# A change to a kernel

A Trainium2 kernel in Tile for eight cores. Each change is traced through the code before it is run; then its result is given, and at the end why.

## The inputs

From the reference program:

~~~python
kernel_name = 'mk_early_fusion_d1_tok_img1024_r4_6f1664'
~~~

The reference program's inputs, by name, type and shape, before any split over the cores:

~~~text
x: bfloat16 [16, 512, 256, 4]
txt: bfloat16 [16, 128, 256]
L0_tok_weight: bfloat16 [256, 4]
L0_tok_weighted_sum: bfloat16 [256, 256]
L0_attn_Wq: bfloat16 [256, 256]
L0_attn_bq: bfloat16 [256]
L0_attn_Wk: bfloat16 [256, 256]
L0_attn_bk: bfloat16 [256]
L0_attn_Wv: bfloat16 [256, 256]
L0_attn_bv: bfloat16 [256]
L0_attn_Wo: bfloat16 [256, 256]
L0_attn_bo: bfloat16 [256]
L0_ffn_sim_matrix: bfloat16 [256, 16]
L0_ffn_gates: bfloat16 [16]
L0_ffn_q_proj: bfloat16 [16, 256, 128]
L0_ffn_k_proj: bfloat16 [16, 256, 128]
L0_ffn_v_proj: bfloat16 [16, 256, 128]
L0_ffn_o_proj: bfloat16 [16, 128, 256]
~~~

## The kernel

This version passes the check below.

~~~python
import numpy as np
from concourse import bass, mybir
from concourse.libnrt import PhysicalAddress, get_dma_mask_from_physical, logical_to_physical_core_id
from concourse.masks import make_identity
ACT = mybir.ActivationFunctionType
OP = mybir.AluOpType
AX = mybir.AxisListType
F32 = mybir.dt.float32
BF = mybir.dt.bfloat16
CORES = ("core_a", "core_b", "hbm")
NB = 2
NT = 5
P = 128
def input_shard_spec():
    return {"x": (CORES, None, None, None), "txt": (CORES, None, None)}
def kernel(tc, ins, outs):
    nc = tc.nc
    out = outs[0]
    x, txt = ins["x"], ins["txt"]
    recv = nc.dram_tensor("recv", [8 * NB, NT * P, 256], BF)
    wdr = nc.dram_tensor("wdr", [NB * NT, 16 * P], BF)
    with tc.sbuf_pool(name="const", bufs=1) as cp, tc.sbuf_pool(name="work", bufs=2) as wp, \
            tc.psum_pool(name="ps", bufs=2) as pp:
        def two_k(name):
            return wp.tile([P, 1024], BF, name=name, tag="pT", bufs=13)
        def four_k(name):
            return wp.tile([P, 2048], BF, name=name, tag="wb", bufs=7)
        def bank2():
            return pp.tile([P, 2, 512], F32, tag="s", name="s")
        def acc():
            return pp.tile([P, 512], F32, tag="acc", name="acc", bufs=1)
        def mbank():
            return pp.tile([P, 512], F32, tag="m", name="m", bufs=2)
        def tbank(shape, dt=BF):
            return pp.tile(shape, dt, tag="t", name="t", bufs=1)
        xs = {(b, t): two_k(f"x{b}{t}") for b in range(NB) for t in range(4)}
        txts = cp.tile([P, NB, 256], BF, name="txts")
        stage = four_k("stage")
        ws_n = stage[:, 0:512].rearrange("p (h i) -> p h i", h=2)
        wbc = stage[:, 512:1536]
        wnat = four_k("wnat")
        wn = {n: wnat[:, 512 * i:512 * i + 512].rearrange("p (h i) -> p h i", h=2) for i, n in enumerate("qkvo")}
        def load_x(b, t):
            nc.sync.dma_start(out=xs[b, t][:], in_=x[b, t * P:(t + 1) * P, :, :].rearrange("p i d -> p (i d)"))
        def load_w(n):
            nc.scalar.dma_start(out=wn[n], in_=ins[f"L0_attn_W{n}"][:, :].rearrange("(h p) i -> p h i", p=P))
        ident = cp.tile([P, P], BF, name="ident")
        make_identity(nc, ident[:])
        nc.sync.dma_start(out=ws_n, in_=ins["L0_tok_weighted_sum"][:, :].rearrange("(h p) i -> p h i", p=P))
        nc.scalar.dma_start(out=wbc, in_=ins["L0_tok_weight"][:, :].rearrange("o d -> (o d)").partition_broadcast(P))
        load_x(0, 0)
        load_w("o")
        load_x(0, 1)
        bv = cp.tile([P, 2], BF, name="bv")
        nc.scalar.dma_start(out=bv[:], in_=ins["L0_attn_bv"][:].rearrange("(h p) -> p h", p=P))
        bo = cp.tile([P, 256], BF, name="bo")
        nc.scalar.dma_start(out=bo[:], in_=ins["L0_attn_bo"][:].partition_broadcast(P))
        load_x(0, 2)
        nc.scalar.dma_start(out=txts[:], in_=txt[:, :, :].rearrange("b p c -> p b c"))
        load_x(0, 3)
        for n in "qkv":
            load_w(n)
        brow = wp.tile([P, 8, P], BF, name="brow", tag="xw", bufs=5)[0:1, :, :].rearrange("p a c -> p (a c)").rearrange("p (n h d) -> p n h d", n=2, d=32)
        nc.vector.memset(brow[:, 0, :, :], 0.0)
        nc.vector.memset(brow[:, 1, :, :], 1.0)
        for n in range(2):
            nc.sync.dma_start(out=brow[:, n, :, 0:16], in_=ins["L0_attn_b" + "qk"[n]][:].rearrange("(o h d) -> o h d", o=1, d=16))
        for t in range(4):
            load_x(1, t)
        sim = cp.tile([P, 2, 16], BF, name="sim")
        nc.sync.dma_start(out=sim[:], in_=ins["L0_ffn_sim_matrix"][:, :].rearrange("(p h) e -> p h e", p=P))
        gt = cp.tile([P, 16], BF, name="gt")
        nc.sync.dma_start(out=gt[:], in_=ins["L0_ffn_gates"][:].partition_broadcast(P))
        wq, wk, wv = (cp.tile([P, 16, 2, 128], BF, name=f"moe_{n}") for n in "qkv")
        wo = cp.tile([P, 16, 256], BF, name="moe_o")
        for n, w in (("q", wq), ("k", wk), ("v", wv)):
            nc.sync.dma_start(out=w[:], in_=ins[f"L0_ffn_{n}_proj"][:, :, :].rearrange("e (p h) c -> p e h c", p=P))
        nc.sync.dma_start(out=wo[:], in_=ins["L0_ffn_o_proj"][:, :, :].rearrange("e h c -> h e c"))
        onesf = cp.tile([P, P], F32, name="onesf")
        nc.vector.memset(onesf[:], 1.0)
        mj = cp.tile([P, 4], F32, name="mj")
        nc.vector.memset(mj[:], 0.0)
        for j in range(4):
            nc.vector.memset(mj[32 * j:32 * j + 32, j:j + 1], 1.0)
        mhalf = cp.tile([P, 16], F32, name="mhalf")
        nc.gpsimd.memset(mhalf[:], -0.5)
        io16 = cp.tile([P, 16], F32, name="io16")
        nc.gpsimd.iota(io16[:], pattern=[[1, 16]], base=0, channel_multiplier=0, allow_small_or_imprecise_dtypes=True)
        warm = pp.tile([P, 512], F32, tag="acc", name="warm", bufs=1)
        wsrc = two_k("wsrc")
        nc.vector.memset(wsrc[:, 0:512], 0.0)
        for _ in range(16):
            nc.tensor.matmul(warm[:], lhsT=wsrc[:, 0:P], rhs=wsrc[:, 0:512], start=True, stop=True)
        def transposed(src, dst_view, eng):
            ps = tbank([P, 2, 2, P])
            for ch in range(2):
                for oh in range(2):
                    nc.tensor.transpose(ps[:, ch, oh, :], src[:, oh, ch * P:(ch + 1) * P], ident[:])
            eng(dst_view, ps)
        wc = four_k("wc")[:].rearrange("p (a d o) -> p a d o", a=2, d=4)
        wsT = cp.tile([P, 2, 256], BF, name="wsT")
        transposed(ws_n, wsT, lambda d, ps: nc.vector.tensor_copy(d[:], ps[:].rearrange("p a b c -> p a (b c)")))
        wbv = wbc.rearrange("p (o d) -> p d o", d=4)
        for ih in range(2):
            for d in range(4):
                nc.vector.tensor_mul(wc[:, ih, d, :], wsT[:, ih, :], wbv[:, d, :])
        wqkT = [cp.tile([P, 2, 16, 32], BF, name=f"w{n}T") for n in "qk"]
        for w in wqkT:
            nc.vector.memset(w[:, :, :, 16:32], 0.0)
        wvT = cp.tile([P, 2, 256], BF, name="wvT")
        woT = cp.tile([P, 2, 256], BF, name="woT")
        bqkf = cp.tile([P, 2, 4], F32, name="bqkf")
        b2 = cp.tile([P, 256], F32, name="b2")
        simf = cp.tile([P, 2, 16], F32, name="simf")
        sn = cp.tile([P, 2, 16], BF, name="sn")
        snn = cp.tile([P, 16], F32, name="snn")
        sig = cp.tile([P, 16], F32, name="sig")
        hb = cp.tile([P, NB, NT, 256], F32, name="hb")
        xn1T = cp.tile([P, NB, 2, NT * P], BF, name="xn1T")
        qkT = cp.tile([P, NB, 2, 4, NT * P], BF, name="qkT")
        qT, kT = (qkT[:, :, n, :, :] for n in range(2))
        v = cp.tile([P, NB, NT, 16, 17], BF, name="v")
        nc.gpsimd.memset(v[:, :, :, :, 16:17], 1.0)
        neg = cp.tile([P, P], F32, name="neg")
        nc.gpsimd.memset(neg[:], 0.0)
        nc.gpsimd.affine_select(out=neg[:], in_=neg[:], compare_op=OP.is_ge, fill=-1e30, base=0, pattern=[[-1, P]], channel_multiplier=1)
        h2 = cp.tile([P, NB, NT, 256], F32, name="h2")
        sums = cp.tile([P, NB, NT, 16], F32, name="sums")
        fq = cp.tile([P, NB, NT * P], BF, name="fq")
        fk = cp.tile([P, NB, NT * P], BF, name="fk")
        fv = cp.tile([P, NB, NT, P], BF, name="fv")
        outs_sb = cp.tile([P, NB, NT, 256], BF, name="outs_sb")
        redoing = [False]
        def wt_(shape, dt, name, bufs=2):
            if redoing[0]:
                return wp.tile(shape, dt, name=name + "_r", bufs=1)
            return wp.tile(shape, dt, name=name, bufs=bufs)
        def norm_tile(src, dst, norm=False):
            st = wt_([P, 6], F32, name="st", bufs=4)
            mv = wt_([P, 2], F32, name="mv", bufs=4)
            va = wt_([P, 2], F32, name="va", bufs=4)
            rs = wt_([P, 2], F32, name="rs", bufs=4)
            nc.vector.bn_stats(st[:], src)
            nc.vector.bn_aggr(mv[:], st[:])
            n = 1 + norm
            nc.vector.tensor_scalar(va[:, 0:1], mv[:, 1:2], 1e-5, None, op0=OP.add)
            if norm:
                nc.vector.tensor_scalar(va[:, 1:2], mv[:, 1:2], 256.0, 1e-36, op0=OP.mult, op1=OP.max)
            nc.gpsimd.tensor_tensor(rs[:, 0:n], va[:, 0:n], mhalf[:, 0:n], op=OP.pow)
            nc.vector.tensor_scalar(dst, src, mv[:, 0:1], rs[:, 0:1], op0=OP.subtract, op1=OP.mult)
            if norm:
                rn = wt_([P, 1], F32, name="rn", bufs=4)
                nc.vector.tensor_scalar(rn[:], rs[:, 1:2], va[:, 0:1], rs[:, 0:1], op0=OP.mult, op1=OP.mult)
                nc.vector.tensor_scalar(rn[:], rn[:], 1e12, None, op0=OP.min)
                return rn
        now = [0.0]
        done = {}
        free = {"s": [0.0, 0.0], "acc": [0.0], "t": [0.0], "m": [0.0, 0.0], "pT": [0.0] * 5, "wb": [0.0] * 4}
        act = [0.0]
        dve = [0.0]
        def mm(out_, lhsT, rhs, start, stop):
            n = 1
            for d in rhs.shape[1:]:
                n *= d
            nc.tensor.matmul(out_, lhsT=lhsT, rhs=rhs, start=start, stop=stop)
            now[0] += max(n, 64) / 1950.0 + 0.003
        def tp(out_, in_):
            nc.tensor.transpose(out_, in_, ident[:])
            now[0] += P / 1950.0 + 0.003
        def take(tag):
            free[tag].sort()
            return free[tag].pop(0)
        def give(tag, after=0.0, n=1):
            free[tag] += [now[0] + after] * n
        def on_act(cost):
            act[0] = max(act[0], now[0] + 0.25) + cost
            return act[0] - now[0]
        def on_dve(cost, start=0.2):
            dve[0] = max(dve[0], now[0] + start) + cost
            return dve[0] - now[0] + 0.1
        def ready_at(w):
            t = 0.0
            for item in w:
                if isinstance(item, float):
                    t = max(t, item)
                elif isinstance(item, tuple) or item == "prep":
                    if item not in done:
                        return None
                    t = max(t, done[item])
                else:
                    if not free[item]:
                        return None
                    t = max(t, min(free[item]))
            return t
        def run(procs):
            procs = [[g, ()] for g in procs]
            while procs:
                best, first = None, None
                for p in procs:
                    t = ready_at(p[1])
                    if t is None:
                        continue
                    if t <= now[0]:
                        best = p
                        break
                    if first is None or t < first:
                        first = t
                if best is None:
                    assert first is not None, [p[1] for p in procs]
                    now[0] = first
                    continue
                try:
                    best[1] = tuple(next(best[0]))
                except StopIteration:
                    procs.remove(best)
        def after(us):
            return now[0] + us
        def prep():
            for n, dst in (("o", woT), ("q", wqkT[0]), ("k", wqkT[1]), ("v", wvT)):
                yield ["m"]
                take("m")
                ps = mbank()[:].bitcast(BF)[:, 0:512].rearrange("p (a b c) -> p a b c", a=2, b=2)
                for ch in range(2):
                    for oh in range(2):
                        tp(ps[:, ch, oh, :], wn[n][:, oh, ch * P:(ch + 1) * P])
                for ch in range(2):
                    if n in "qk":
                        nc.scalar.copy(dst[:, ch, :, 0:16], ps[:, ch, :, :].rearrange("p a (h d) -> p (a h) d", d=16))
                    else:
                        nc.scalar.copy(dst[:, ch, :], ps[:, ch, :, :].rearrange("p a c -> p (a c)"))
                give("m", on_act(0.5))
                if n == "o":
                    yield ["acc", act[0] + 0.1]
                    take("acc")
                    ps = acc()
                    for ch in range(2):
                        mm(ps[:, 0:256], bv[:, ch:ch + 1].to_broadcast([P, P]), woT[:, ch, :], ch == 0, ch == 1)
                    nc.vector.tensor_add(b2[:], ps[:, 0:256], bo[:])
                    done[("b2",)] = now[0]
                    give("acc", on_dve(0.35))
                    yield ["acc"]
                    take("acc")
                    ps = acc()
                    for n in range(2):
                        for g in range(4):
                            mm(ps[:, 4 * n + g:4 * n + g + 1], brow[0:1, n, 4 * g:4 * g + 4, :].rearrange("p a c -> p (a c)"),
                               brow[0:1, 1, 0, 31:32], True, True)
                    nc.vector.tensor_copy(bqkf[:].rearrange("p a b -> p (a b)"), ps[:, 0:8])
                    give("acc", on_dve(0.1))
            done["prep"] = after(on_act(0.0))
        def prep_router():
            nc.vector.tensor_mul(simf[:], sim[:], sim[:])
            yield ["acc"]
            take("acc")
            ps = acc()
            for ch in range(2):
                mm(ps[:, 0:16], onesf[:], simf[:, ch, :], ch == 0, ch == 1)
            nc.vector.tensor_scalar(snn[:], ps[:, 0:16], 1e-24, None, op0=OP.max)
            give("acc", on_dve(0.1))
            nc.gpsimd.tensor_tensor(snn[:], snn[:], mhalf[:], op=OP.pow)
            nc.vector.tensor_mul(sn[:], sim[:], snn[:].unsqueeze(1).to_broadcast([P, 2, 16]))
            nc.scalar.activation(sig[:], gt[:], ACT.Tanh, scale=0.5)
            nc.vector.tensor_scalar(sig[:], sig[:], 0.5, 0.5, op0=OP.mult, op1=OP.add)
            done[("router",)] = after(4.0)
        def tok(b, t):
            if t < 4:
                tag = "t" if b else "s"
                yield [tag]
                take(tag)
                pt = tbank([P, 8, P])[:] if b else pp.tile([P, 2048], BF, tag="s", name="sx")[:, 0:1024].rearrange("p (a c) -> p a c", a=8)
                xv = xs[b, t][:].rearrange("p (h i d) -> p h d i", h=2, d=4)
                for ih in range(2):
                    for d in range(4):
                        tp(pt[:, ih * 4 + d, :], xv[:, ih, d, :])
                xT = wp.tile([P, 8, P], BF, name="xT", tag="xw", bufs=5)
                nc.scalar.copy(xT[:, 0:4, :], pt[:, 0:4, :])
                nc.vector.tensor_copy(xT[:, 4:8, :], pt[:, 4:8, :])
                lat = max(on_act(0.5), on_dve(0.35))
                give(tag, lat)
                give("pT")
                yield ["m", after(lat), ("b2",)]
                take("m")
                ph = mbank()
                for k in range(8):
                    mm(ph[:, 0:256], xT[:, k, :], wc[:, k // 4, k % 4, :], k == 0, k == 7)
                h = ph[:, 0:256]
            else:
                yield [("b2",)]
                h = txts[:, b, :]
            xn = wp.tile([P, 256], BF, name="xn1", bufs=4)
            norm_tile(h, xn[:])
            on_dve(0.5)
            dve[0] += 0.5
            lat = on_dve(0.5) + 0.4
            nc.vector.tensor_add(hb[:, b, t, :], h, b2[:])
            if t < 4:
                give("m", on_dve(0.35))
            yield ["t", after(lat)]
            take("t")
            pt = tbank([P, 2, P])
            for ch in range(2):
                tp(pt[:, ch, :], xn[:, ch * P:(ch + 1) * P])
            nc.scalar.copy(xn1T[:, b, :, t * P:(t + 1) * P], pt[:])
            lat = on_act(0.3)
            give("t", lat)
            done["tok", b, t] = after(lat)
            if b == 1 and all(("tok", b, i) in done for i in range(NT)):
                give("wb")
        def qkv(b):
            yield ["prep"] + [("tok", b, t) for t in range(NT)]
            for n in range(2):
                for g in range(4):
                    yield ["s"]
                    take("s")
                    ps = bank2()
                    pf = ps[:].rearrange("p a c -> p (a c)")
                    for lo, hi in ((0, 512), (512, 640)):
                        for ch in range(2):
                            mm(pf[:, lo:hi], wqkT[n][:, ch, 4 * g:4 * g + 4, :].rearrange("p a c -> p (a c)"), xn1T[:, b, ch, lo:hi], ch == 0, ch == 1)
                    dst = (qT, kT)[n][:, b, g, :]
                    nc.scalar.activation(dst, pf[:, 0:640], ACT.Identity, bias=bqkf[:, n, g:g + 1])
                    lat = on_act(0.7)
                    give("s", lat)
            for t in range(NT):
                yield ["m"]
                take("m")
                ps = mbank()
                for ch in range(2):
                    mm(ps[:, 0:256], xn1T[:, b, ch, t * P:(t + 1) * P], wvT[:, ch, :], ch == 0, ch == 1)
                nc.vector.tensor_copy(v[:, b, t, :, 0:16], ps[:, 0:256].rearrange("p (h d) -> p h d", d=16))
                give("m", on_dve(0.35))
            done["q", b] = after(0.8)
        def true_max(b):
            for qt in range(NT):
                nk = (qt + 1) * P
                mx = wp.tile([P, 4, 4, 32], BF, name="mx", bufs=1)
                nc.vector.memset(mx[:], 0.0)
                for h in range(16):
                    g, j = h // 4, h % 4
                    qh = wp.tile([P, P], BF, name="qh")
                    nc.vector.tensor_scalar(qh[:], qT[:, b, g, qt * P:nk], mj[:, j:j + 1], None, op0=OP.mult)
                    ps = bank2()
                    pf = ps[:].rearrange("p a c -> p (a c)")
                    for lo, hi in ((0, min(nk, 512)), (512, nk)):
                        if lo < hi:
                            nc.tensor.matmul(pf[:, lo:hi], lhsT=qh[:], rhs=kT[:, b, g, lo:hi], start=True, stop=True)
                    nc.vector.tensor_add(pf[:, nk - P:nk], pf[:, nk - P:nk], neg[:])
                    nc.vector.tensor_reduce(mx[:, g, j, 16:17], pf[:, 0:nk], axis=AX.X, op=OP.max, negate=True)
                pt = tbank([P, 4, P])
                for g in range(4):
                    nc.tensor.transpose(pt[:, g, :], mx[:, g, :, :].rearrange("p a c -> p (a c)"), ident[:])
                nc.vector.tensor_add(qT[:, b, :, qt * P:nk], qT[:, b, :, qt * P:nk], pt[:])
        def checked(b):
            yield [("sum", b, t) for t in range(NT)] + ["acc"]
            take("acc")
            ps = acc()
            mn = wp.tile([P, 2], F32, name="mn")
            ok = wp.tile([P, 1], F32, name="ok")
            sm = sums[:, b, :, :].rearrange("p t h -> p (t h)")
            nc.vector.tensor_reduce(mn[:, 0:1], sm, axis=AX.X, op=OP.max)
            nc.vector.tensor_reduce(mn[:, 1:2], sm, axis=AX.X, op=OP.min)
            nc.vector.tensor_scalar(ok[:], mn[:, 0:1], 1e30, None, op0=OP.is_lt)
            nc.vector.scalar_tensor_tensor(ok[:], in0=mn[:, 1:2], scalar=1e-30, in1=ok[:], op0=OP.is_gt, op1=OP.mult)
            mm(ps[:, 0:1], onesf[:], ok[:], True, True)
            fl = wp.tile([P, 1], mybir.dt.int32, name="fl")
            nc.vector.tensor_scalar(fl[:], ps[:, 0:1], P - 0.5, None, op0=OP.is_gt)
            give("acc", 2.0)
            yield [after(2.0), ("proj", b), "acc"]
            safe = nc.values_load(fl[0:1, 0:1], min_val=0, max_val=1)
            with tc.If(safe < 1):
                keep = now[0], act[0], dve[0], dict(free), dict(done)
                now[0] = act[0] = dve[0] = 0.0
                free.update({"s": [0.0, 0.0], "acc": [0.0], "t": [0.0], "m": [0.0, 0.0], "pT": [0.0] * 5, "wb": [0.0] * NT})
                for k in [k for k in done if len(k) > 2 and k[1] == b and k[0] in ("exp", "w", "sum")]:
                    del done[k]
                redoing[0] = True
                true_max(b)
                run([scores(b)] + [chain(b, t) for t in range(NT)])
                run([moe(b)])
                redoing[0] = False
                now[0], act[0], dve[0], old, olddone = keep
                free.update(old)
                done.clear()
                done.update(olddone)
            done["moe", b] = after(0.3)
        pT = {}
        def scores(b):
            yield [("q", b)]
            for qt in range(NT):
                qz = wp.tile([P, 4, 4, P], BF, name="qz", bufs=2)
                for j in range(4):
                    nc.vector.tensor_scalar(qz[:, :, j, :], qT[:, b, :, qt * P:(qt + 1) * P], mj[:, j:j + 1], None, op0=OP.mult)
                lat = on_dve(1.1)
                if qt == 0:
                    yield [after(lat)]
                units = [(kt, gp) for kt in reversed(range(qt + 1)) for gp in range(2)]
                if redoing[0]:
                    units.sort(key=lambda u: u[1])
                for kt, gp in units:
                    yield ["s", "pT"]
                    take("s")
                    take("pT")
                    ps = bank2()
                    for gg in range(2):
                        g = 2 * gp + gg
                        mm(ps[:, gg, :], kT[:, b, g, kt * P:(kt + 1) * P], qz[:, g, :, :].rearrange("p j q -> p (j q)"), True, True)
                    dst = (wp.tile([P, 1024], BF, name="pTr", tag="xw", bufs=5) if redoing[0] else two_k("pT"))[:]
                    pT[b, qt, gp, kt] = dst.rearrange("p (g j q) -> p g j q", g=2, j=4)
                    nc.scalar.activation(dst, ps[:].rearrange("p a c -> p (a c)"), ACT.Exp, scale=0.25)
                    if kt == qt:
                        nc.gpsimd.affine_select(out=dst, in_=dst, compare_op=OP.is_ge, fill=0.0, base=0,
                                                pattern=[[0, 8], [1, P]], channel_multiplier=-1)
                    give("s", on_act(0.91) + 0.1)
                    if kt == (qt if redoing[0] and qt == 0 else 0):
                        done["exp", b, qt, gp] = act[0] + (1.3 if qt == 0 else 0.2)
        wb = {}
        xT2 = {}
        def chain(b, t):
            yield [("exp", b, t, 0), "acc"]
            take("acc")
            po = acc()
            pv = po[:, 0:272].rearrange("p (h d) -> p h d", d=17)
            for h in range(16):
                for kt in range(t + 1):
                    mm(pv[:, h, :], pT[b, t, h // 8, kt][:, h // 4 % 2, h % 4, :], v[:, b, kt, h, :], kt == 0, kt == t)
                if h % 8 == 7:
                    give("pT", 0.1, t + 1)
                if h % 4 == 3 and h < 15:
                    yield [("exp", b, t, 1)] if h == 7 else []
            rc = wt_([P, 16, 1], F32, name="rc")
            nc.vector.reciprocal(rc[:], pv[:, :, 16:17])
            nc.vector.tensor_copy(sums[:, b, t, :].unsqueeze(2), pv[:, :, 16:17])
            done["sum", b, t] = after(0.8)
            at = wt_([P, 256], BF, name="at")
            nc.vector.tensor_mul(at[:].rearrange("p (h d) -> p h d", d=16), pv[:, :, 0:16], rc[:].to_broadcast([P, 16, 16]))
            lat = on_dve(0.5)
            give("acc", lat)
            yield [after(lat), "t"]
            take("t")
            pt = tbank([P, 2, P])
            for ch in range(2):
                tp(pt[:, ch, :], at[:, ch * P:(ch + 1) * P])
            aT = wt_([P, 2, P], BF, name="aT")
            nc.vector.tensor_copy(aT[:], pt[:])
            lat = on_dve(0.2)
            give("t", lat)
            yield [after(lat), "acc"]
            take("acc")
            ph = acc()
            for ch in range(2):
                mm(ph[:, 0:256], aT[:, ch, :], woT[:, ch, :], ch == 0, ch == 1)
            nc.vector.tensor_add(h2[:, b, t, :], ph[:, 0:256], hb[:, b, t, :])
            give("acc", on_dve(0.35))
            xn = wt_([P, 256], BF, name="xn2")
            n2 = norm_tile(h2[:, b, t, :], xn[:], norm=True)
            on_dve(0.6)
            yield [after(on_dve(0.6, 2.0)), "t"]
            take("t")
            pt = tbank([P, 2, P])
            xv = xn[:].rearrange("p (c h) -> p h c", h=2)
            for ch in range(2):
                tp(pt[:, ch, :], xv[:, ch, :])
            xT = xT2[b, t] = xT2[b, t] if redoing[0] else wp.tile([P, 2, P], BF, name="xn2T", bufs=10)
            nc.vector.tensor_copy(xT[:], pt[:])
            lat = on_dve(0.2)
            give("t", lat)
            yield [after(lat), "acc", ("router",)]
            take("acc")
            pl = acc()
            for ch in range(2):
                mm(pl[:, 0:16], xT[:, ch, :], sn[:, ch, :], ch == 0, ch == 1)
            lg = wt_([P, 16], F32, name="lg")
            nc.vector.scalar_tensor_tensor(lg[:], in0=pl[:, 0:16], scalar=n2[:], in1=sig[:], op0=OP.mult, op1=OP.subtract)
            give("acc", on_dve(0.15))
            m8 = wt_([P, 8], F32, name="m8")
            i8 = wt_([P, 8], mybir.dt.uint32, name="i8")
            nc.vector.max_with_indices(m8[:], i8[:], lg[:])
            ie = wt_([P, 2], F32, name="ie")
            nc.vector.tensor_copy(ie[:], i8[:, 0:2])
            fb = wt_([P, 16], F32, name="fb")
            f2 = wt_([P, 16], F32, name="f2")
            nc.vector.tensor_scalar(f2[:], io16[:], ie[:, 1:2], None, op0=OP.is_equal)
            nc.vector.scalar_tensor_tensor(fb[:], in0=io16[:], scalar=ie[:, 0:1], in1=f2[:], op0=OP.is_equal, op1=OP.add)
            ia = wt_([P, 1], F32, name="ia")
            nc.vector.tensor_scalar(ia[:], m8[:, 0:1], 0.0, None, op0=OP.is_le)
            mk = wt_([P, 16], F32, name="mk")
            nc.vector.tensor_scalar(mk[:], lg[:], 0.0, None, op0=OP.is_gt)
            nc.vector.scalar_tensor_tensor(mk[:], in0=fb[:], scalar=ia[:], in1=mk[:], op0=OP.mult, op1=OP.add)
            gm = wt_([P, 1], F32, name="gm")
            nc.vector.tensor_scalar(gm[:], m8[:, 0:1], 0.0, -1.0, op0=OP.max, op1=OP.mult)
            nc.vector.tensor_scalar(lg[:], lg[:], 0.0, None, op0=OP.max)
            nc.scalar.activation(lg[:], lg[:], ACT.Exp, bias=gm[:])
            ws = wt_([P, 1], F32, name="ws")
            we = wt_([P, 16], F32, name="we")
            nc.vector.scalar_tensor_tensor(we[:], in0=lg[:], scalar=1.0, in1=mk[:], op0=OP.mult, op1=OP.mult, accum_out=ws[:])
            nc.vector.reciprocal(ws[:], ws[:])
            wbf = wt_([P, 16], BF, name="wbf", bufs=10)
            nc.vector.tensor_scalar(wbf[:], we[:], ws[:], None, op0=OP.mult)
            on_dve(1.0)
            yield [after(on_dve(0.3, 2.8) + 0.3), "t", "wb"]
            take("t")
            take("wb")
            pw = tbank([16, P])
            tp(pw[:], wbf[:])
            wt = wt_([16, P], BF, name="wt")
            nc.vector.tensor_copy(wt[:], pw[:])
            give("t", on_dve(0.15))
            i = b * NT + t
            nc.sync.dma_start(out=wdr[i, :].rearrange("(e t) -> e t", e=16), in_=wt[:])
            w = wb[b, t] = wb[b, t] if redoing[0] else four_k("wb")[:].rearrange("p (e t) -> p e t", e=16)
            nc.sync.dma_start(out=w.rearrange("p e t -> p (e t)"), in_=wdr[i, :].partition_broadcast(P))
            done["w", b, t] = after(8.5)
        def moe(b):
            if b and not redoing[0]:
                yield [("moe", 0)]
            for t in range(NT):
                yield [("w", b, t)]
                w = wb[b, t]
                xT = xT2[b, t]
                xw = []
                for i in range(4):
                    xw.append(wp.tile([P, 4, 2, P], BF, name="xw", bufs=5))
                    (nc.gpsimd if i == 3 else nc.vector).tensor_mul(xw[i][:], xT[:].unsqueeze(1).to_broadcast([P, 4, 2, P]), w[:, 4 * i:4 * i + 4, :].unsqueeze(2).to_broadcast([P, 4, 2, P]))
                yield [after(on_dve(1.8))]
                for n, wt in enumerate((wq, wk, wv)):
                    yield ["m"]
                    take("m")
                    ps = mbank()
                    for i in range(32):
                        if i % 8 == 0 and i:
                            yield []
                        a, m = wt[:, i // 2, i % 2, :], xw[i // 8][:, i // 2 % 4, i % 2, :]
                        if n == 2:
                            a, m = m, a
                        mm(ps[:, 0:P], a, m, i == 0, i == 31)
                    dst = fv[:, b, t, :] if n == 2 else (fq, fk)[n][:, b, t * P:(t + 1) * P]
                    nc.scalar.copy(dst, ps[:, 0:P])
                    give("m", 0.6)
            done["proj", b] = after(0.6)
        sc = float(1.0 / np.sqrt(128.0))
        def ffn(b, t):
            yield [("moe", b), "s"]
            take("s")
            ps = bank2()
            pf = ps[:].rearrange("p a c -> p (a c)")
            for lo, hi in ((0, 512), (512, 640)):
                mm(pf[:, lo:hi], fq[:, b, t * P:(t + 1) * P], fk[:, b, lo:hi], True, True)
            m = wp.tile([P, 1], F32, name="fm")
            nc.vector.tensor_reduce(m[:], pf[:, 0:640], axis=AX.X, op=OP.max)
            nc.vector.tensor_scalar(m[:], m[:], -sc, None, op0=OP.mult)
            pr = wp.tile([P, 640], BF, name="pr")
            rsum = wp.tile([P, 1], F32, name="rsum", bufs=4)
            nc.scalar.activation(pr[:], pf[:, 0:640], ACT.Exp, scale=sc, bias=m[:], accum_out=rsum[:])
            nc.vector.reciprocal(rsum[:], rsum[:])
            lat = on_dve(0.8) + 0.9
            give("s", lat)
            yield [after(lat + 0.1), "t"]
            take("t")
            pt = tbank([P, NT, P])
            for kt in range(NT):
                tp(pt[:, kt, :], pr[:, kt * P:(kt + 1) * P])
            fpT = wp.tile([P, NT, P], BF, name="fpT")
            nc.scalar.copy(fpT[:], pt[:])
            give("t", 1.1)
            yield [after(1.2), "acc"]
            take("acc")
            po = acc()
            for kt in range(NT):
                mm(po[:, 0:P], fv[:, b, kt, :], fpT[:, kt, :], kt == 0, kt == NT - 1)
            oT = wp.tile([P, P], BF, name="oT")
            nc.scalar.copy(oT[:], po[:, 0:P])
            give("acc", 0.6)
            ow = []
            for i in range(2):
                ow.append(wp.tile([P, 8, P], BF, name="ow", bufs=3))
                (nc.gpsimd if i else nc.vector).tensor_mul(ow[i][:], oT[:].unsqueeze(1).to_broadcast([P, 8, P]), wb[b, t][:, 8 * i:8 * i + 8, :])
            give("wb", 2.0)
            on_dve(0.6, 0.6)
            yield [after(2.0), "m"]
            take("m")
            pe = mbank()
            for e in range(16):
                mm(pe[:, 0:256], ow[e // 8][:, e % 8, :], wo[:, e, :], e == 0, e == 15)
                if e % 4 == 3 and e < 15:
                    yield []
            nc.vector.scalar_tensor_tensor(outs_sb[:, b, t, :], in0=pe[:, 0:256], scalar=rsum[:], in1=h2[:, b, t, :], op0=OP.mult, op1=OP.add)
            give("m", 0.8)
            nc.sync.dma_start(out=out[b, t * P:(t + 1) * P, :], in_=outs_sb[:, b, t, :])
            done["out", b, t] = now[0]
        def routes(arm, r):
            base = arm.logical - arm.logical % 8
            dst = logical_to_physical_core_id(base, arm.node_id_4)
            mask = get_dma_mask_from_physical(logical_to_physical_core_id(base + r, arm.node_id_4), dst)
            return [i for i in range(16) if mask >> i & 1][:4], PhysicalAddress.from_phys(dst, node_id=arm.node_id_4)
        def send(c, s, b, t0, t1):
            for arm in tc.SwitchCoreId([mybir.EngineType.Pool], n=128):
                r = arm.logical % 8
                if r:
                    eng, pa = routes(arm, r)
                    c.remote_dma(recv[r * NB + b, t0 * P:t1 * P, :].rearrange("(t p) c -> p t c", p=P),
                                 outs_sb[:, b, t0:t1, :], remote_sem=c.sems[s], pid=pa.pnc, routing_id=pa.rid,
                                 dma_engine_mask=sum(1 << i for i in eng))
                elif s == 0:
                    c.wait_entry_barrier(synchronizes=[recv[:, :, :]])
        def collect(c, pieces):
            for arm in tc.SwitchCoreId([mybir.EngineType.Pool, mybir.EngineType.SP], n=128):
                for s, b, t0, t1 in pieces if arm.logical % 8 == 0 else ():
                    c.wait_inc(c.sems[s], sum(len(routes(arm, r)[0]) for r in range(1, 8)), acquire=[recv[:, :, :]])
                    tok = slice(t0 * P, t1 * P)
                    nc.sync.dma_start(out=out[:, :, :].rearrange("(r b) t c -> r b t c", b=NB)[1:8, b, tok, :],
                                      in_=recv[:, :, :].rearrange("(r b) t c -> r b t c", b=NB)[1:8, b, tok, :])
        def sends(c, s_, b, t0, t1):
            yield [("out", b, t) for t in range(t0, t1)]
            send(c, s_, b, t0, t1)
            done["sent", s_] = after(6.0)
        def collects(c, pieces):
            yield [("sent", p[0]) for p in pieces]
            collect(c, pieces)
        with tc.collective(replica_groups=[list(range(8))], sems=5, shared_outs=[recv[:, :, :]]) as c:
            with tc.manual_schedule(engines={mybir.EngineType.PE}):
                procs = [tok(0, t) for t in (0, 1, 2, 3, 4)] + [prep(), qkv(0), scores(0)]
                procs += [tok(1, t) for t in range(NT)] + [qkv(1), prep_router(), scores(1)]
                procs += [chain(b, t) for b in range(NB) for t in range(NT)]
                procs += [checked(0), moe(0)] + [ffn(0, t) for t in range(NT)] + [sends(c, 0, 0, 0, NT), checked(1), moe(1), collects(c, [(0, 0, 0, NT)])]
                procs += [ffn(1, t) for t in range(NT)]
                procs += [sends(c, t, 1, 0 if t == 1 else t, t + 1) for t in range(1, NT)]
                run(procs)
            collect(c, [(t, 1, 0 if t == 1 else t, t + 1) for t in range(1, NT)])
~~~

## The check

Each version is built for the chip and then run in the instruction-level simulator with its race detector on. The run must end, and the outputs must be finite and agree with the reference within bounds. A version can fail by a data race, a semaphore race, a deadlock, NaN or inf, wrong values, a read of memory that it has not written, or a refusal by the build. The simulator fills memory that was never written with NaN and refuses most reads of bytes that still belong to an earlier tile. Tile gives a tile its slot at its first write; tiles of one tag take their slots in the order in which the code first writes them, while other ready work may be reordered; a deadlock over slots is found when the kernel is built.

## Change 1, to the kernel above

~~~diff
--- before.py
+++ after.py
@@ -135,18 +135,21 @@
             if redoing[0]:
                 return wp.tile(shape, dt, name=name + "_r", bufs=1)
             return wp.tile(shape, dt, name=name, bufs=bufs)
-        def norm_tile(src, dst, norm=False):
+        def norm_stats(src, norm=False):
             st = wt_([P, 6], F32, name="st", bufs=4)
             mv = wt_([P, 2], F32, name="mv", bufs=4)
             va = wt_([P, 2], F32, name="va", bufs=4)
             rs = wt_([P, 2], F32, name="rs", bufs=4)
             nc.vector.bn_stats(st[:], src)
             nc.vector.bn_aggr(mv[:], st[:])
-            n = 1 + norm
             nc.vector.tensor_scalar(va[:, 0:1], mv[:, 1:2], 1e-5, None, op0=OP.add)
             if norm:
                 nc.vector.tensor_scalar(va[:, 1:2], mv[:, 1:2], 256.0, 1e-36, op0=OP.mult, op1=OP.max)
+            n = 1 + norm
             nc.gpsimd.tensor_tensor(rs[:, 0:n], va[:, 0:n], mhalf[:, 0:n], op=OP.pow)
+            return mv, va, rs
+        def norm_apply(src, dst, stats, norm=False):
+            mv, va, rs = stats
             nc.vector.tensor_scalar(dst, src, mv[:, 0:1], rs[:, 0:1], op0=OP.subtract, op1=OP.mult)
             if norm:
                 rn = wt_([P, 1], F32, name="rn", bufs=4)
@@ -288,10 +291,10 @@
                 yield [("b2",)]
                 h = txts[:, b, :]
             xn = wp.tile([P, 256], BF, name="xn1", bufs=4)
-            norm_tile(h, xn[:])
-            on_dve(0.5)
-            dve[0] += 0.5
-            lat = on_dve(0.5) + 0.4
+            stats = norm_stats(h)
+            yield [after(on_dve(0.55) + 0.8)]
+            norm_apply(h, xn[:], stats)
+            lat = on_dve(0.5, 0.0) + 0.1
             nc.vector.tensor_add(hb[:, b, t, :], h, b2[:])
             if t < 4:
                 give("m", on_dve(0.35))
@@ -416,7 +419,7 @@
         wb = {}
         xT2 = {}
         def chain(b, t):
-            yield [("exp", b, t, 0), "acc"]
+            yield [("exp", b, t, 0), "acc"] + ([("w", b, t - 1)] if redoing[0] and t else [])
             take("acc")
             po = acc()
             pv = po[:, 0:272].rearrange("p (h d) -> p h d", d=17)
@@ -452,9 +455,10 @@
             nc.vector.tensor_add(h2[:, b, t, :], ph[:, 0:256], hb[:, b, t, :])
             give("acc", on_dve(0.35))
             xn = wt_([P, 256], BF, name="xn2")
-            n2 = norm_tile(h2[:, b, t, :], xn[:], norm=True)
-            on_dve(0.6)
-            yield [after(on_dve(0.6, 2.0)), "t"]
+            stats = norm_stats(h2[:, b, t, :], norm=True)
+            yield [after(on_dve(0.65) + 0.9)]
+            n2 = norm_apply(h2[:, b, t, :], xn[:], stats, norm=True)
+            yield [after(on_dve(0.6, 0.0) + 0.1), "t"]
             take("t")
             pt = tbank([P, 2, P])
             xv = xn[:].rearrange("p (c h) -> p h c", h=2)
@@ -489,15 +493,16 @@
             gm = wt_([P, 1], F32, name="gm")
             nc.vector.tensor_scalar(gm[:], m8[:, 0:1], 0.0, -1.0, op0=OP.max, op1=OP.mult)
             nc.vector.tensor_scalar(lg[:], lg[:], 0.0, None, op0=OP.max)
+            yield [after(on_dve(1.1) + 0.1)]
             nc.scalar.activation(lg[:], lg[:], ACT.Exp, bias=gm[:])
+            yield [after(on_act(0.2) + 0.15)]
             ws = wt_([P, 1], F32, name="ws")
             we = wt_([P, 16], F32, name="we")
             nc.vector.scalar_tensor_tensor(we[:], in0=lg[:], scalar=1.0, in1=mk[:], op0=OP.mult, op1=OP.mult, accum_out=ws[:])
             nc.vector.reciprocal(ws[:], ws[:])
             wbf = wt_([P, 16], BF, name="wbf", bufs=10)
             nc.vector.tensor_scalar(wbf[:], we[:], ws[:], None, op0=OP.mult)
-            on_dve(1.0)
-            yield [after(on_dve(0.3, 2.8) + 0.3), "t", "wb"]
+            yield [after(on_dve(0.5, 0.0) + 0.1), "t", "wb"]
             take("t")
             take("wb")
             pw = tbank([16, P])
@@ -510,6 +515,7 @@
             w = wb[b, t] = wb[b, t] if redoing[0] else four_k("wb")[:].rearrange("p (e t) -> p e t", e=16)
             nc.sync.dma_start(out=w.rearrange("p e t -> p (e t)"), in_=wdr[i, :].partition_broadcast(P))
             done["w", b, t] = after(8.5)
+        sc = float(1.0 / np.sqrt(128.0))
         def moe(b):
             if b and not redoing[0]:
                 yield [("moe", 0)]
@@ -534,10 +540,12 @@
                             a, m = m, a
                         mm(ps[:, 0:P], a, m, i == 0, i == 31)
                     dst = fv[:, b, t, :] if n == 2 else (fq, fk)[n][:, b, t * P:(t + 1) * P]
-                    nc.scalar.copy(dst, ps[:, 0:P])
-                    give("m", 0.6)
+                    if n == 0:
+                        nc.scalar.activation(dst, ps[:, 0:P], ACT.Copy, scale=sc)
+                    else:
+                        nc.scalar.copy(dst, ps[:, 0:P])
+                    give("m", on_act(0.2))
             done["proj", b] = after(0.6)
-        sc = float(1.0 / np.sqrt(128.0))
         def ffn(b, t):
             yield [("moe", b), "s"]
             take("s")
@@ -545,14 +553,13 @@
             pf = ps[:].rearrange("p a c -> p (a c)")
             for lo, hi in ((0, 512), (512, 640)):
                 mm(pf[:, lo:hi], fq[:, b, t * P:(t + 1) * P], fk[:, b, lo:hi], True, True)
-            m = wp.tile([P, 1], F32, name="fm")
-            nc.vector.tensor_reduce(m[:], pf[:, 0:640], axis=AX.X, op=OP.max)
-            nc.vector.tensor_scalar(m[:], m[:], -sc, None, op0=OP.mult)
+            m = wp.tile([P, 1], F32, name="fm", bufs=4)
+            nc.vector.tensor_reduce(m[:], pf[:, 0:640], axis=AX.X, op=OP.max, negate=True)
             pr = wp.tile([P, 640], BF, name="pr")
             rsum = wp.tile([P, 1], F32, name="rsum", bufs=4)
-            nc.scalar.activation(pr[:], pf[:, 0:640], ACT.Exp, scale=sc, bias=m[:], accum_out=rsum[:])
-            nc.vector.reciprocal(rsum[:], rsum[:])
-            lat = on_dve(0.8) + 0.9
+            yield [after(on_dve(0.75) + 0.1)]
+            nc.scalar.activation(pr[:], pf[:, 0:640], ACT.Exp, bias=m[:], accum_out=rsum[:])
+            lat = on_act(0.75)
             give("s", lat)
             yield [after(lat + 0.1), "t"]
             take("t")
@@ -561,30 +568,34 @@
                 tp(pt[:, kt, :], pr[:, kt * P:(kt + 1) * P])
             fpT = wp.tile([P, NT, P], BF, name="fpT")
             nc.scalar.copy(fpT[:], pt[:])
-            give("t", 1.1)
-            yield [after(1.2), "acc"]
+            lat = on_act(0.65)
+            give("t", lat)
+            yield [after(lat + 0.1), "acc"]
             take("acc")
             po = acc()
             for kt in range(NT):
                 mm(po[:, 0:P], fv[:, b, kt, :], fpT[:, kt, :], kt == 0, kt == NT - 1)
             oT = wp.tile([P, P], BF, name="oT")
             nc.scalar.copy(oT[:], po[:, 0:P])
-            give("acc", 0.6)
+            lat = on_act(0.2)
+            give("acc", lat)
+            yield [after(lat + 0.05)]
             ow = []
             for i in range(2):
                 ow.append(wp.tile([P, 8, P], BF, name="ow", bufs=3))
                 (nc.gpsimd if i else nc.vector).tensor_mul(ow[i][:], oT[:].unsqueeze(1).to_broadcast([P, 8, P]), wb[b, t][:, 8 * i:8 * i + 8, :])
             give("wb", 2.0)
-            on_dve(0.6, 0.6)
-            yield [after(2.0), "m"]
+            on_dve(0.6)
+            yield [after(0.9), "m"]
             take("m")
             pe = mbank()
             for e in range(16):
                 mm(pe[:, 0:256], ow[e // 8][:, e % 8, :], wo[:, e, :], e == 0, e == 15)
                 if e % 4 == 3 and e < 15:
                     yield []
+            nc.vector.reciprocal(rsum[:], rsum[:])
             nc.vector.scalar_tensor_tensor(outs_sb[:, b, t, :], in0=pe[:, 0:256], scalar=rsum[:], in1=h2[:, b, t, :], op0=OP.mult, op1=OP.add)
-            give("m", 0.8)
+            give("m", on_dve(0.5))
             nc.sync.dma_start(out=out[b, t * P:(t + 1) * P, :], in_=outs_sb[:, b, t, :])
             done["out", b, t] = now[0]
         def routes(arm, r):
@@ -617,7 +628,7 @@
             yield [("sent", p[0]) for p in pieces]
             collect(c, pieces)
         with tc.collective(replica_groups=[list(range(8))], sems=5, shared_outs=[recv[:, :, :]]) as c:
-            with tc.manual_schedule(engines={mybir.EngineType.PE}):
+            with tc.manual_schedule(engines={mybir.EngineType.PE, mybir.EngineType.DVE, mybir.EngineType.Activation}):
                 procs = [tok(0, t) for t in (0, 1, 2, 3, 4)] + [prep(), qkv(0), scores(0)]
                 procs += [tok(1, t) for t in range(NT)] + [qkv(1), prep_router(), scores(1)]
                 procs += [chain(b, t) for b in range(NB) for t in range(NT)]
~~~

### Trace

1. Hunks in order.
 - `norm_tile` splits into `norm_stats` (writes tags `st`, `mv`, `va`, `rs`, four slots each) and `norm_apply` (reads `mv`, `rs` and, with `norm`, `va`; writes `dst` and `rn`).
 - `tok` yields between the halves, holding its `m` bank.
 - `chain` gains a gate on `("w", b, t - 1)` in the redo, a yield between the norm halves, and two yields around the `ACT.Exp` on `lg`.
 - `sc` moves above `moe`; the query copy becomes `ACT.Copy` with `scale=sc`.
 - `ffn` uses `negate=True`, gives `fm` four slots, drops the scale in the exp, yields more, and moves `reciprocal(rsum)` to the end.
 - `manual_schedule` now also fixes the order of DVE and Activation.

2. Arithmetic in `ffn`. `fq` becomes sc·q, so `pf` holds sc·qk. `m` is minus its row maximum, and `Exp(pf + m)` equals the old exp(sc·qk − sc·max). sc is positive, so the maximum is the same element. `rsum` is still the raw sum until `reciprocal` runs, just before the `scalar_tensor_tensor` that reads it. The redo calls the same `moe`, so its `fq` is scaled too. The values agree up to bf16 rounding.

3. Legality. The Trainium skill (ScalarE) says an activation computes func(scale·in + bias), with scale an immediate and bias possibly per partition. `ACT.Copy` reads PSUM and writes bf16 to SBUF. `tensor_reduce(..., negate=True)` is the form in `true_max`. `dst` and `mv`/`rs` have the same operands as before. Nothing new touches PSUM from GpSimd. `sc` is defined before `moe` runs.

4. Space: only `fm` grows, two more padded slots, 64 bytes.
 - Large tags: `pT` 26624, `wb` 28672, `xw` 10240: 65536.
 - Constant pool: about 109376.
 - Larger work tags (`xn1`, `qz`, `mx`, `qh`, `at`, `aT`, `xn2`, `xn2T`, `pr`, `fpT`, `oT`, `ow`, `wt`): 32256, and their `_r` tiles 1792.
 - Small padded tags, including `fm` at 128: about 3328.
 - Total: about 212288 against about 212800 (about 208 KiB). It fits, with about 500 bytes left.

5. The scheduling question. With PE, DVE and ACT all in emission order, a first write that needs a slot can hang if the old tile's last access is emitted later on a fixed queue, or depends on such an op. Each tag whose life now crosses a yield needs a count.

6. `mv`/`va`/`rs`, four slots, at the start. Before `b2`, no tok reaches the stats. After it, tok(0,0) and tok(0,1) take the two `m` banks; tok(0,4) and tok(1,4) need none. tok(0,2) needs an `m` returned by `give("m", ...)`, emitted after `norm_apply`. So at most 2 + 2 = 4 are live, and a fifth is emitted after a release. Later, tok(1,0..3) hold at most two; chains of batch 0 start only after `qkv(0)`, and each of them returns `acc` only after `on_dve(0.35)`, so about two overlap. Closed.

7. `xw` at the start. `brow` plus xT of tok(0,0..3) makes five. Model times: tok(0,0) to 0.55, tok(0,1) to 1.1, prep's "o" to 1.4, tok(0,2) to 1.9, tok(0,3) to 2.5, b2 to 2.7. Then tok(0,0) and tok(0,1) emit their `ph` matmuls to 4.9, and prep reads `brow` to 5.2. Only then does tok(1,0) write the sixth, when the xT of tok(0,0) and tok(0,1) and `brow` have already been read. Closed.

8. `lg` and `mk`, two slots, now live over two yields, and `gm` over one. A third chain's `lg` emitted before the first chain's `we` would block DVE on a later DVE instruction. The life is about 0.35 + 1.3 + 0.6 = 2.3 us. Three logits within 2.3 us would overrun. Can three chains bunch so? A chain starts on `("exp", b, t, 0)`, and each exp unit costs 0.91 us of ACT; batch 0 starts are spaced by roughly 4 units or more. The tightest place is chains (0,4), (1,0), (1,1): (1,0) follows by two units but waits behind the 2.9 us PV of (0,4), and (1,1) follows by about four more units, so a third is about 3.6 us later. Two overlap, not three, on this estimate. It is not proved by a resource count, so some risk stays.

9. The redo, with one slot per `_r` tag. Interleaved chains would block DVE at `mv_r` or `lg_r`. The gate makes chain t wait for `done["w", b, t-1]`, set at the end of the previous chain, and the old keys are deleted for this b. Only one chain is active. `scores` still runs ahead, but counts five `pT` entries against the five `xw` slots; units sorted by gp let qt=4 use five, and `give("pT", 0.1, t + 1)` frees them after eight heads. `moe(b)` runs afterwards. No cycle.

10. `rsum`, four slots, five tiles per batch, held to the last line. Run from 0 on `ffn(0,·)`: exps at about 1.5, 2.2, 4.0, 4.7, and the fifth at 6.45. The first ffn's `pe` starts at 6.9 and its final DVE op is emitted near 9.0. So the fifth exp is emitted before the first `rsum` is released, and ACT stalls there. Is it a cycle?

11. Follow what releases it: the DVE op needs `pe`; `pe` needs both `ow` tiles, emitted near 5.9 from an `oT` copy emitted near 4.7, ahead of the fifth exp. `pe`'s `m` slot comes from `moe(0)` copies, emitted earlier still. Could `moe(1)` insert an ACT copy holding `m`? `free["wb"]` is 4 plus one `give`, all five used by batch 0, so chain(1,0) gets `wb` only after the first `give("wb", 2.0)`, and its weights take 8.5 more; `moe(1)` cannot be there. A tail of chain(1,0) inside the window uses `t`, last released by an fpT copy emitted near 6.0, before the fifth exp. ffn(0) precedes the other ffns in `procs`, so `yield []` returns to it first. The stall ends. In batch 1 nothing else remains.

12. Would `scores(1)` still be emitting exps then? `moe(0)` needs about 33 us of PE at lower priority than `scores(1)`, so it ends well after. This rests on the time model, not on a gate.

13. Other ffn tags. `pr` (2): the third exp at 4.0 follows the first tp at 2.8. `fm` (4): the fifth reduce at 5.3 follows the first exp at 1.5. `fpT` (2): third at 5.6, first `po` at 4.4. `ow` (3): the second ffn's second `ow` follows the first's `pe`, which has priority. Closed.

14. Races. All new yields only move emission; Tile orders each RAW, WAR and WAW pair, and `give` figures are a model, not a wait. The remote sends and their semaphores are untouched.

15. Weighing. No value, space or legality fault was found. The riskiest new access is the fifth `rsum` write under a fixed ACT order, closed by `oT` and `ow` being emitted before it and by ffn(0)'s place in `procs`. The residue is a slot deadlock by `lg` bunching. The forecast is a pass, with deadlock as the main alternative.

Verdict before the run: it passes the check (chance of passing: 73 in 100).

### Result

The version passed the check.

## Why change 1 passed

A near version deadlocked:

~~~text
concourse.bass_interp.DeadlockException: Deadlock detected!
Tile mv_r_3694 (needed by I-3698, InstBNStatsAggregate from kernel.py::144) is waiting for a slot of tag 'mv_r' (without tag= or offset=, a tile's tag is its name) of pool 'work' (bufs=1); all of that tag's slots are held by mv_r_3673.
If the tiles on a line above must be live at the same time, raise bufs= for their tag or give some of them another tag.
Core 0, ins I-3699, InstTensorScalarPtr from kernel.py::145 deadlocked waiting for instruction I-3698, InstBNStatsAggregate from kernel.py::144 to complete in instruction I-3699
[cut]
~~~

From that version to this one:

~~~diff
--- before.py
+++ after.py
@@ -420,5 +420,5 @@
         xT2 = {}
         def chain(b, t):
-            yield [("exp", b, t, 0), "acc"]
+            yield [("exp", b, t, 0), "acc"] + ([("w", b, t - 1)] if redoing[0] and t else [])
             take("acc")
             po = acc()
~~~

The riskiest place is the fallback under `tc.If(safe < 1)`. There `wt_` gives each `_r` tag one slot, and DVE now runs in emission order. The change puts a yield between `norm_stats`, which writes `mv`, and `norm_apply`, whose `tensor_scalar(dst, src, mv[:, 0:1], ...)` is its last read.

If the scheduler resumes another chain at that yield, the new chain's `bn_aggr` needs the slot that only a later DVE instruction frees. The near version showed this: I-3698, the `InstBNStatsAggregate`, waits for tag `mv_r`, held by `mv_r_3673`; I-3699 waits behind it. The message does not name the holder's reader, but the code leaves one: `norm_stats` has no yield inside it, and the only access to `mv` after it is the earlier chain's `norm_apply`, queued behind on DVE.

The passing line adds `("w", b, t - 1)` to the first yield when `redoing[0] and t`. That key is set only at the end of the previous chain, and the stale `w` keys are deleted before the redo. So the chains run one at a time.

In the original kernel `norm_tile` had no yield, and DVE was not under `manual_schedule`. The deciding rule, that a tile waits for a slot of its tag, comes from the message; the emission order comes from the code. The near version yields no program, so nothing of it reaches a chip.

The trace in hindsight. The forecast was right. Step 9 decided it: it named the one-slot `_r` tags, `mv_r` as a blocking tag, and the gate that closes it. The space sum recounts to 212288 bytes against about 212800.

Steps 6, 7, 8, 10, 11, 12 and 13 lean on the scheduler's time model, and step 8 says of `lg` "It is not proved by a resource count". The pass settles that no slot cycle exists in the order as emitted, including the fifth `rsum` and the `lg` bunching. The trace's slot deadlock is absent from the passing version.

To carry over. When a change splits a helper with a yield and fixes an engine's order, check every tag live across the yield against its slot count, including fallback paths that cut it to one, and find the gate that keeps a second chain out.
